# A change to a kernel

A Trainium2 kernel in raw Bass. Each change is traced through the code before it is run; then its result is given, and at the end why.

## The inputs

From the reference program:

~~~python
kernel_name = 'mk_xattn_ffn_d1_seqx_r4_ac5f2b'
~~~

The reference program's inputs, by name, type and shape:

~~~text
x: float32 [128, 128, 256]
ctx_1024: float32 [128, 128, 256]
L0_xattn_Wq: float32 [256, 256]
L0_xattn_bq: float32 [256]
L0_xattn_Wkv: float32 [256, 512]
L0_xattn_bkv: float32 [512]
L0_xattn_Wo: float32 [256, 256]
L0_xattn_bo: float32 [256]
L0_ffn_w_router: float32 [256]
L0_ffn_w_block: float32 [256, 256]
~~~

## The kernel

This version passes the check below.

~~~python
import math
from contextlib import ExitStack
import concourse.bass as bass
from concourse import mybir
def cross_attention_routed_ffn(
    nc: bass.Bass,
    x: bass.AP,
    ctx_in: bass.AP,
    w_q: bass.AP,
    b_q: bass.AP,
    w_kv: bass.AP,
    b_kv: bass.AP,
    w_o: bass.AP,
    b_o: bass.AP,
    w_router: bass.AP,
    w_block: bass.AP,
    out: bass.AP,
):
    f32 = mybir.dt.float32
    f32r = mybir.dt.float32r
    ALU = mybir.AluOpType
    ACT = mybir.ActivationFunctionType
    AX = mybir.AxisListType
    B, T, E = x.shape
    H = 16
    D = E // H
    P = 128
    C = E // P
    J = 4
    KEEP = int(T * 0.75)
    DROP = T - KEEP
    EPS = 1e-5
    LOWEST = -3.4028234663852886e38
    SCALE = 1.0 / D ** 0.5
    assert T == P and E == C * P and B % 16 == 0 and DROP % 8 == 0
    GROUP = 8
    R = 16
    CUBIC = 0.044715
    SLOPE = (2.0 / math.pi) ** 0.5
    ZW = E + 2
    ctx = ExitStack()
    with ctx:
        def sb(name, shape, dt=f32):
            return ctx.enter_context(nc.sbuf_tensor(name, shape, dt))
        def sem(name):
            return ctx.enter_context(nc.semaphore(name))
        x_sb = sb("x_sb", [P, R, E])
        c_sb = sb("c_sb", [P, 8, E])
        xhat = sb("xhat", [P, 4, E])
        t_hi = sb("t_hi", [P, 4, 2, C, 2 * T], f32r)
        t_lo = sb("t_lo", [P, 4, 2, C, 2 * T], f32r)
        q_raw = sb("q_raw", [P, 2, C, 2, T])
        q_eo = sb("q_eo", [P, 2, 2, C, 2, T])
        k_sb = sb("k_sb", [P, 2, C, 2 * T])
        v_sb = sb("v_sb", [P, 2, E])
        v_pad = sb("v_pad", [P, 2, H // 2, 3, D])
        e_sb = sb("e_sb", [P, 4, J, C, 2, T])
        o_sb = sb("o_sb", [P, 2, E])
        x1_sb = sb("x1_sb", [P, R, E])
        xt_sb = sb("xt_sb", [P, 2, E])
        z_sb = sb("z_sb", [P, R, ZW])
        g_sb = sb("g_sb", [P, 4, E])
        w_hi = {n: sb(f"w_{n}_hi", [P, C, E], f32r) for n in "qkv"}
        w_lo = {n: sb(f"w_{n}_lo", [P, C, E], f32r) for n in "qkv"}
        w_o_sb = sb("w_o_sb", [P, C, E])
        w_z_sb = sb("w_z_sb", [P, C, ZW])
        bq_sb = sb("bq_sb", [P, C])
        bk_sb = sb("bk_sb", [P, C])
        bv_sb = sb("bv_sb", [P, E])
        bo_sb = sb("bo_sb", [P, E])
        ident = sb("ident", [P, P])
        minus_mean = sb("minus_mean", [P, P])
        eps_sb = sb("eps_sb", [P, 2])
        minus_half = sb("minus_half", [P, 2])
        st1 = sb("st1", [P, 4, 6])
        mv1 = sb("mv1", [P, R, 2])
        neg_m1 = sb("neg_m1", [P, R])
        ve1 = sb("ve1", [P, R])
        rstd1 = sb("rstd1", [P, R])
        st2 = sb("st2", [P, 4, 6])
        mv2 = sb("mv2", [P, R, 2])
        ve2 = sb("ve2", [P, R])
        rstd2 = sb("rstd2", [P, R])
        neg_max = sb("neg_max", [P, 4, H])
        sums = sb("sums", [P, 4, H])
        recip = sb("recip", [P, 4, H])
        cand = sb("cand", [GROUP, T])
        top8 = sb("top8", [GROUP, 8])
        keep_row = sb("keep_row", [GROUP, T])
        half_keep = sb("half_keep", [P, 2, GROUP])
        drop_rstd = sb("drop_rstd", [P, 2, GROUP])
        alpha = sb("alpha", [P, 2, GROUP])
        beta = sb("beta", [P, 2, GROUP])
        raw = z_sb[:, :, :].rearrange("p b e -> p (b e)")
        raw_w, at = {}, 0
        for n in "qkv":
            raw_w[n] = raw[:, at:at + C * E].rearrange("p (c e) -> p c e", c=C)
            at += C * E
        ps_s = ctx.enter_context(nc.psum_tensor("ps_s", [P, J + 1, C, 2, T], f32))
        ps_t = ctx.enter_context(nc.psum_tensor("ps_t", [P, 512], f32))
        ps_a = ctx.enter_context(nc.psum_tensor("ps_a", [P, 512], f32))
        ps_q = ctx.enter_context(nc.psum_tensor("ps_q", [P, 512], f32))
        ps_attn, ps_v, ps_proj = ps_a[:, 0:E], ps_a[:, E:2 * E], ps_a[:, E:2 * E]
        ps_xt = ps_q[:, 0:E]
        ps_z = ps_t[:, 0:ZW]
        ps_fifth = ps_s[:, J, :, :, :].rearrange("p c q t -> p (c q t)")
        ps_cand, ps_keep, ps_mean = ps_fifth[0:GROUP, 0:T], ps_fifth[:, T:T + GROUP], ps_a[:, 0:ZW]
        def bank(b, j):
            return J if j == 0 and b % 2 == 1 else j
        def inputs_bank(b):
            return ps_a if b == 1 else ps_t
        def has(b):
            return 0 <= b < B
        def upto(b):
            return min(b + 1, B)
        def pair(b):
            return b % R // 2
        def landed(b):
            return b // R * 16 + 16
        x_in = [sem(f"x_in{i}") for i in range(8)]
        c_in = [sem(f"c_in{i}") for i in range(8)]
        stored = [sem(f"stored{i}") for i in range(8)]
        w_in = {n: sem(f"w_{n}_in") for n in "qkvoz"}
        qk_bias_in, vo_bias_in = sem("qk_bias_in"), sem("vo_bias_in")
        const_ready = sem("const_ready")
        mask_step = sem("mask_step")
        v_pad_zero = sem("v_pad_zero")
        bq_scaled = sem("bq_scaled")
        w_hi_ready = {n: sem(f"w_{n}_hi_ready") for n in "qkv"}
        w_lo_ready = {n: sem(f"w_{n}_lo_ready") for n in "qkv"}
        w_mean_mm, w_z_ready = sem("w_mean_mm"), sem("w_z_ready")
        st1_ready, mv1_ready, ve1_ready, rstd1_ready = sem("st1_r"), sem("mv1_r"), sem("ve1_r"), sem("rstd1_r")
        st2_ready, mv2_ready, ve2_ready, rstd2_ready = sem("st2_r"), sem("mv2_r"), sem("ve2_r"), sem("rstd2_r")
        xhat_ready = sem("xhat_ready")
        xb_ready = sem("xb_ready")
        t_mm = sem("t_mm")
        t_hi_ready = sem("t_hi_ready")
        t_lo_ready = sem("t_lo_ready")
        q_mm = sem("q_mm")
        q_raw_ready = sem("q_raw_ready")
        q_eo_zero = sem("q_eo_zero")
        q_eo_in = [sem(f"q_eo_in{i}") for i in range(2)]
        k_mm = sem("k_mm")
        k_ready = sem("k_ready")
        s_mm = [sem(f"s_mm{j}") for j in range(J)]
        max_ready = [sem(f"max_ready{j}") for j in range(J)]
        exp_ready = [sem(f"exp_ready{j}") for j in range(J)]
        recip_ready = sem("recip_ready")
        v_mm = sem("v_mm")
        v_ready = sem("v_ready")
        v_pad_ready = sem("v_pad_ready")
        a_mm = sem("a_mm")
        o_ready = sem("o_ready")
        o_mm = sem("o_mm")
        x1_ready = sem("x1_ready")
        xt_mm = sem("xt_mm")
        xt_ready = sem("xt_ready")
        z_mm = sem("z_mm")
        z_ready = sem("z_ready")
        square_ready = sem("square_ready")
        factor_ready = sem("factor_ready")
        cubic_ready = sem("cubic_ready")
        tanh_ready = sem("tanh_ready")
        gelu_ready, gelu_sum_ready = sem("gelu_ready"), sem("gelu_sum_ready")
        score_mm = sem("score_mm")
        cand_ready = sem("cand_ready")
        top_found = sem("top_found")
        top_dropped = sem("top_dropped")
        keep_row_ready = sem("keep_row_ready")
        keep_mm = sem("keep_mm")
        keep_col_ready = sem("keep_col_ready")
        beta_ready = sem("beta_ready")
        u_ready, u_act_ready = sem("u_ready"), sem("u_act_ready")
        square_act_ready, gelu_dve_ready = sem("square_act_ready"), sem("gelu_dve_ready")
        final_ready = sem("final_ready")
        block = ctx.enter_context(nc.Block())
        U_ON_ACT = tuple(range(B - 13, B - 8)) + tuple(range(B - 5, B))
        SQUARE_ON_ACT, GELU_ON_DVE = B - 5, B - 7
        def u_on_act(b):
            return sum(1 for n in U_ON_ACT if n <= b)
        @block.sync
        def _(sp):
            def load_x(b):
                if b % 2 == 0 and has(b):
                    if has(b - R):
                        sp.wait_ge(x1_ready, upto(b + 1 - R))
                    sp.dma_start(x_sb[:, b % R:b % R + 2, :],
                                 x[b:b + 2, :, :].rearrange("b t e -> t b e")).then_inc(x_in[pair(b)], 16)
            def load_c(b):
                if b % 2 == 0 and has(b):
                    if has(b - 8):
                        sp.wait_ge(t_mm, upto(b - 7))
                    sp.dma_start(c_sb[:, b % 8:b % 8 + 2, :],
                                 ctx_in[b:b + 2, :, :].rearrange("b t e -> t b e")).then_inc(c_in[pair(b)], 16)
            def store(b):
                if b % 2 == 0 and has(b):
                    sp.wait_ge(final_ready, upto(b + 1))
                    sp.dma_start(out[b:b + 2, :, :].rearrange("b t e -> t b e"),
                                 z_sb[:, b % R:b % R + 2, 0:E]).then_inc(stored[pair(b)], 16)
            def queries_even_odd(b):
                if b % 2 == 0 and has(b):
                    n = (b // 2) % 2
                    if b == 0:
                        sp.wait_ge(q_eo_zero, 1)
                    sp.wait_ge(q_raw_ready, upto(b + 1))
                    if has(b - 4):
                        sp.wait_ge(s_mm[J - 1], upto(b - 3))
                    for par in range(2):
                        for j in range(J):
                            rows = slice(32 * j + D * par, 32 * j + D * par + D)
                            sp.dma_start(q_eo[rows, n, par, :, :, :], q_raw[rows, n, :, :, :]).then_inc(q_eo_in[n], 16)
            load_x(0)
            sp.dma_start(raw_w["q"], w_q.rearrange("(c p) e -> p c e", p=P)).then_inc(w_in["q"], 16)
            load_c(0)
            sp.dma_start(raw_w["k"], w_kv[:, 0:E].rearrange("(c p) e -> p c e", p=P)).then_inc(w_in["k"], 16)
            load_x(2)
            with nc.allow_non_contiguous_dma(reason="vectors of 256 elements, once"):
                sp.dma_start(bq_sb[:, :], b_q.rearrange("(c p) -> p c", p=P)).then_inc(qk_bias_in, 16)
                sp.dma_start(bk_sb[:, :], b_kv[0:E].rearrange("(c p) -> p c", p=P)).then_inc(qk_bias_in, 16)
            load_c(2)
            load_x(4)
            sp.dma_start(raw_w["v"], w_kv[:, E:2 * E].rearrange("(c p) e -> p c e", p=P)).then_inc(w_in["v"], 16)
            load_c(4)
            load_x(6)
            sp.dma_start(w_z_sb[:, :, 0:E], w_block.rearrange("(c p) e -> p c e", p=P)).then_inc(w_in["z"], 16)
            with nc.allow_non_contiguous_dma(reason="a vector of 256 elements, once"):
                sp.dma_start(w_z_sb[:, :, E:E + 1], w_router.rearrange("(c p a) -> p c a", p=P, a=1)).then_inc(w_in["z"], 16)
            sp.dma_start(bv_sb[:, :], b_kv[E:2 * E].rearrange("(a e) -> a e", a=1).to_broadcast([P, E])).then_inc(vo_bias_in, 16)
            sp.dma_start(bo_sb[:, :], b_o.rearrange("(a e) -> a e", a=1).to_broadcast([P, E])).then_inc(vo_bias_in, 16)
            queries_even_odd(0)
            load_x(8)
            sp.dma_start(w_o_sb[:, :, :], w_o.rearrange("(c p) e -> p c e", p=P)).then_inc(w_in["o"], 16)
            load_c(6)
            load_x(10)
            load_x(12)
            queries_even_odd(2)
            for s in range(0, B + 18):
                queries_even_odd(s + 3)
                load_c(s + 8)
                store(s - 17)
                load_x(s + 13)
            for n in range(8):
                sp.wait_ge(stored[n], B)
        @block.tensor
        def _(pe):
            pe.wait_ge(const_ready, 1)
            for n in range(20):
                nc.tensor.transpose(ps_s[:, 0, 0, n % 2, :], ident[:, :], ident[:, :])
            def three_terms(dst, lhs, rhs):
                terms = [(a, b) for a, b in ((0, 0), (1, 0), (0, 1))]
                for c in range(C):
                    for n, (a, b) in enumerate(terms):
                        last = nc.tensor.matmul(dst, lhs(a, c), rhs(b, c), start=(c == 0 and n == 0),
                                                stop=(c == C - 1 and n == len(terms) - 1))
                return last
            def full_terms(dst, lhs, rhs):
                for c in range(C):
                    last = nc.tensor.matmul(dst, lhs(c), rhs(c), start=(c == 0), stop=(c == C - 1))
                return last
            def mean_of_block_weights():
                pe.wait_ge(w_in["z"], 32)
                pe.wait_ge(t_lo_ready, upto(1))
                full_terms(ps_mean, lambda c: minus_mean[:, :], lambda c: w_z_sb[:, c, :]).then_inc(w_mean_mm, 1)
            def scores(b):
                if not has(b):
                    return
                r2, h = (b // 2) % 2, b % 2
                if h == 0:
                    pe.wait_ge(q_eo_in[r2], (b // 4 + 1) * 128)
                    pe.wait_ge(k_ready, upto(b + 1))
                if has(b - 1):
                    pe.wait_ge(exp_ready[3], upto(b - 1))
                    pe.wait_ge(exp_ready[1], upto(b - 1))
                    pe.wait_ge(exp_ready[2], upto(b - 1))
                if has(b - 2):
                    pe.wait_ge(exp_ready[0], upto(b - 2))
                if b % GROUP == 5 and has(b - 13):
                    pe.wait_ge(cand_ready, upto(b - 13 + 7))
                if b % GROUP == 1 and has(b - 17):
                    pe.wait_ge(keep_col_ready, upto(b - 17 + 7))
                for c in range(C):
                    for j in range(J):
                        rows = slice(32 * j, 32 * j + 32)
                        mm = nc.tensor.matmul(ps_s[:, bank(b, j), c, :, :], k_sb[rows, r2, c, h * T:(h + 1) * T],
                                              q_eo[rows, r2, :, c, h, :], start=True, stop=True)
                        if c == C - 1:
                            mm.then_inc(s_mm[j], 1)
            def transpose_inputs(b):
                if not has(b):
                    return
                pe.wait_ge(xhat_ready, upto(b))
                if b % 2 == 0:
                    pe.wait_ge(c_in[pair(b)], landed(b))
                if has(b - 10):
                    pe.wait_ge(z_ready, upto(b - 10))
                elif b == 2:
                    pe.wait_ge(t_lo_ready, upto(0))
                elif b > 2:
                    pe.wait_ge(t_lo_ready, upto(b - 1))
                for kind in range(2):
                    for c in range(C):
                        src = (xhat[:, b % 4, c * P:(c + 1) * P] if kind == 0
                               else c_sb[:, b % 8, c * P:(c + 1) * P])
                        n = kind * C + c
                        mm = nc.tensor.transpose(inputs_bank(b)[:, n * T:(n + 1) * T], src, ident[:, :])
                mm.then_inc(t_mm, 1)
            def transpose_x1(b):
                if not has(b):
                    return
                pe.wait_ge(x1_ready, upto(b))
                if b % 2 == 1:
                    pe.wait_ge(k_ready, upto(b + 5))
                else:
                    pe.wait_ge(q_raw_ready, upto(b + 6))
                if not has(b + 6):
                    pe.wait_ge(xt_ready, upto(b - 1))
                for c in range(C):
                    mm = nc.tensor.transpose(ps_xt[:, c * T:(c + 1) * T], x1_sb[:, b % R, c * P:(c + 1) * P], ident[:, :])
                mm.then_inc(xt_mm, 1)
            def attention(b):
                if not has(b):
                    return
                pe.wait_ge(v_pad_ready, upto(b))
                if b == B - 2:
                    pe.wait_ge(v_ready, upto(b + 1))
                elif has(b - 1):
                    pe.wait_ge(x1_ready, upto(b - 1))
                for c in range(C):
                    for par in range(2):
                        for j in range(J):
                            mm = nc.tensor.matmul(ps_attn[32 * j:32 * j + 32, c * T:(c + 1) * T],
                                                  v_pad[:, b % 2, c * J + j, par:par + 2, :].rearrange("p a d -> p (a d)"),
                                                  e_sb[:, b % 4, j, c, par, :],
                                                  start=(par == 0), stop=(par == 1))
                mm.then_inc(a_mm, 1)
            def values(b):
                if not has(b):
                    return
                if b == 0:
                    pe.wait_ge(w_lo_ready["v"], 1)
                    pe.wait_ge(w_z_ready, 1)
                if b == B - 1:
                    pe.wait_ge(x1_ready, upto(b - 2))
                elif has(b - 1):
                    pe.wait_ge(o_ready, upto(b - 1))
                n, h = (b // 2) % 4, b % 2
                three_terms(ps_v,
                            lambda a, c: (t_hi, t_lo)[a][:, n, 1, c, h * T:(h + 1) * T],
                            lambda a, c: (w_hi, w_lo)[a]["v"][:, c, :]).then_inc(v_mm, 1)
            def block_product(b):
                if not has(b):
                    return
                pe.wait_ge(xt_ready, upto(b))
                pe.wait_ge(t_lo_ready, upto(b + 9))
                if has(b - 1) and not has(b + 9):
                    pe.wait_ge(z_ready, upto(b - 1))
                full_terms(ps_z,
                           lambda c: xt_sb[:, b % 2, c * T:(c + 1) * T],
                           lambda c: w_z_sb[:, c, :]).then_inc(z_mm, 1)
            def queries_or_keys(b, kind):
                if b % 2 or not has(b):
                    return
                w = "qk"[kind]
                if kind == 0:
                    pe.wait_ge(t_lo_ready, upto(b + 1))
                    if has(b - 7):
                        pe.wait_ge(xt_ready, upto(b - 7))
                    elif has(b - 2):
                        pe.wait_ge(k_ready, upto(b - 1))
                else:
                    pe.wait_ge(t_lo_ready, upto(b + 1))
                    if has(b - 6):
                        pe.wait_ge(xt_ready, upto(b - 6))
                    else:
                        pe.wait_ge(q_raw_ready, upto(b + 1))
                if b == 0:
                    pe.wait_ge(w_lo_ready[w], 1)
                for m in range(C):
                    mm = three_terms(ps_q[:, m * 2 * T:(m + 1) * 2 * T],
                                     lambda a, c: (w_hi, w_lo)[a][w][:, c, m * P:(m + 1) * P],
                                     lambda a, c: (t_hi, t_lo)[a][:, (b // 2) % 4, kind, c, :])
                mm.then_inc((q_mm, k_mm)[kind], 2)
            def projection(b):
                if not has(b):
                    return
                pe.wait_ge(o_ready, upto(b))
                pe.wait_ge(v_ready, upto(b + 1))
                if b == 0:
                    pe.wait_ge(w_in["o"], 16)
                full_terms(ps_proj,
                           lambda c: o_sb[:, b % 2, c * T:(c + 1) * T],
                           lambda c: w_o_sb[:, c, :]).then_inc(o_mm, 1)
            def candidates(b):
                if b % GROUP == 0 and has(b):
                    pe.wait_ge(z_ready, upto(b + 7))
                    pe.wait_ge(exp_ready[0], upto(b + 11))
                    r = b % R
                    nc.tensor.transpose(ps_cand, z_sb[:, r:r + GROUP, E], ident[:, :]).then_inc(score_mm, 8)
            def keep_columns(b):
                if b % GROUP == 0 and has(b):
                    pe.wait_ge(keep_row_ready, upto(b + 7))
                    pe.wait_ge(exp_ready[0], upto(b + 15))
                    nc.tensor.transpose(ps_keep, keep_row[:, :], ident[0:GROUP, 0:GROUP]).then_inc(keep_mm, 8)
            transpose_inputs(0)
            transpose_inputs(1)
            queries_or_keys(0, 0)
            transpose_inputs(2)
            queries_or_keys(0, 1)
            transpose_inputs(3)
            scores(0)
            transpose_inputs(4)
            queries_or_keys(2, 0)
            mean_of_block_weights()
            transpose_inputs(5)
            scores(1)
            transpose_inputs(6)
            queries_or_keys(2, 1)
            values(0)
            queries_or_keys(4, 0)
            attention(0)
            for s in range(2, B - 1):
                scores(s)
                transpose_inputs(s + 5)
                values(s - 1)
                queries_or_keys(s + 2, 1)
                queries_or_keys(s + 3, 0)
                keep_columns(s - 16)
                candidates(s - 12)
                projection(s - 2)
                block_product(s - 4)
                transpose_x1(s - 3)
                attention(s - 1)
            scores(B - 1)
            values(B - 2)
            projection(B - 3)
            block_product(B - 5)
            transpose_x1(B - 4)
            values(B - 1)
            attention(B - 2)
            keep_columns(B - 16)
            transpose_x1(B - 3)
            block_product(B - 4)
            projection(B - 2)
            attention(B - 1)
            transpose_x1(B - 2)
            projection(B - 1)
            block_product(B - 3)
            transpose_x1(B - 1)
            block_product(B - 2)
            block_product(B - 1)
            candidates(B - 8)
            keep_columns(B - 8)
        @block.scalar
        def _(act):
            def weights_high(n):
                act.wait_ge(w_in[n], 16)
                nc.scalar.activation(w_hi[n][:, :, :], raw_w[n], ACT.Copy,
                                     scale=SCALE if n == "q" else 1.0).then_inc(w_hi_ready[n], 1)
            def exps(b, j):
                if not has(b):
                    return
                act.wait_ge(max_ready[j], upto(b))
                if j == 3 and has(b - 4):
                    act.wait_ge(a_mm, upto(b - 4))
                for c in range(C):
                    for par in range(2):
                        h = c * 2 * J + 2 * j + par
                        last = nc.scalar.activation(e_sb[:, b % 4, j, c, par, :], ps_s[:, bank(b, j), c, par, :], ACT.Exp,
                                                    bias=neg_max[:, b % 4, h:h + 1],
                                                    accum_out=sums[:, b % 4, h:h + 1])
                last.then_inc(exp_ready[j], 1)
            def inputs_high(b):
                if has(b):
                    act.wait_ge(t_mm, upto(b))
                    if has(b - 8):
                        act.wait_ge(v_mm, upto(b - 8))
                    n, h = (b // 2) % 4, b % 2
                    nc.scalar.copy(t_hi[:, n, :, :, h * T:(h + 1) * T].rearrange("p k c t -> p (k c) t"),
                                   inputs_bank(b)[:, :].rearrange("p (n t) -> p n t", t=T)).then_inc(t_hi_ready, 1)
            def attention_copy(b):
                if has(b):
                    act.wait_ge(a_mm, upto(b))
                    if has(b - 2):
                        act.wait_ge(o_mm, upto(b - 2))
                    nc.scalar.copy(o_sb[:, b % 2, :], ps_attn).then_inc(o_ready, 1)
            def gelu_square(b):
                act.wait_ge(z_ready, upto(b))
                if b - 4 < GELU_ON_DVE:
                    act.wait_ge(gelu_ready, upto(b - 4))
                else:
                    act.wait_ge(gelu_dve_ready, b - 4 - GELU_ON_DVE + 1)
                nc.scalar.activation(g_sb[:, b % 4, :], z_sb[:, b % R, 0:E], ACT.Square).then_inc(square_act_ready, 1)
            def unprocessed(b):
                g, k, r = (b // GROUP) % 2, b % GROUP, b % R
                act.wait_ge(beta_ready, upto(b))
                act.wait_ge(xt_mm, upto(b))
                nc.scalar.activation(x1_sb[:, r, :], x1_sb[:, r, :], ACT.Identity, bias=beta[:, g, k:k + 1],
                                     scale=alpha[:, g, k:k + 1]).then_inc(u_act_ready, 1)
            def gelu_tanh(b):
                if has(b):
                    act.wait_ge(cubic_ready, upto(b))
                    nc.scalar.activation(g_sb[:, b % 4, :], g_sb[:, b % 4, :], ACT.Tanh, scale=SLOPE).then_inc(tanh_ready, 1)
            weights_high("q")
            weights_high("k")
            inputs_high(0)
            inputs_high(1)
            inputs_high(2)
            weights_high("v")
            inputs_high(3)
            exps(0, 3)
            inputs_high(4)
            exps(0, 2)
            inputs_high(5)
            exps(0, 1)
            exps(0, 0)
            exps(1, 3)
            inputs_high(6)
            exps(1, 2)
            exps(1, 1)
            exps(1, 0)
            for s in range(2, B):
                attention_copy(s - 2)
                gelu_tanh(s - 7)
                inputs_high(s + 5)
                exps(s, 3)
                exps(s, 2)
                exps(s, 1)
                exps(s, 0)
            attention_copy(B - 2)
            gelu_square(B - 5)
            gelu_tanh(B - 7)
            gelu_square(B - 4)
            attention_copy(B - 1)
            gelu_tanh(B - 6)
            for b in range(B - 13, B - 8):
                unprocessed(b)
            gelu_tanh(B - 5)
            gelu_square(B - 3)
            gelu_tanh(B - 4)
            gelu_square(B - 2)
            gelu_tanh(B - 3)
            gelu_square(B - 1)
            gelu_tanh(B - 2)
            gelu_tanh(B - 1)
            for b in range(B - 5, B):
                unprocessed(b)
        @block.vector
        def _(dve):
            nc.vector.memset(v_pad[:, :, :, :, :], 0.0).then_inc(v_pad_zero, 1)
            def weights_low(n):
                dve.wait_ge(w_hi_ready[n], 1)
                nc.vector.scalar_tensor_tensor(w_lo[n][:, :, :], raw_w[n], SCALE if n == "q" else 1.0,
                                               w_hi[n][:, :, :].bitcast(f32), ALU.mult,
                                               ALU.subtract).then_inc(w_lo_ready[n], 1)
            def centre_block_weights():
                dve.wait_ge(w_mean_mm, 1)
                for c in range(C):
                    last = nc.vector.tensor_tensor(w_z_sb[:, c, :], w_z_sb[:, c, :], ps_mean, ALU.add)
                last.then_inc(w_z_ready, 1)
            def maxima(b, j):
                if not has(b):
                    return
                dve.wait_ge(s_mm[j], upto(b))
                nc.vector.tensor_reduce(neg_max[:, b % 4, :].rearrange("p (c j q) -> p j c q", c=C, j=J)[:, j, :, :],
                                        ps_s[:, bank(b, j), :, :, :], AX.X, ALU.max, negate=True).then_inc(max_ready[j], 1)
            def x1_transposed(b):
                if has(b):
                    dve.wait_ge(xt_mm, upto(b))
                    if has(b - 2):
                        dve.wait_ge(z_mm, upto(b - 2))
                    nc.vector.tensor_copy(xt_sb[:, b % 2, :], ps_xt).then_inc(xt_ready, 1)
            def residual(b):
                if has(b):
                    dve.wait_ge(o_mm, upto(b))
                    dve.wait_ge(xb_ready, upto(b))
                    nc.vector.tensor_tensor(x1_sb[:, b % R, :], ps_proj, x_sb[:, b % R, :],
                                            ALU.add).then_inc(x1_ready, 1)
            def stats2(b):
                if has(b):
                    dve.wait_ge(x1_ready, upto(b))
                    nc.vector.bn_stats(st2[:, b % 4, :], x1_sb[:, b % R, :]).then_inc(st2_ready, 1)
            def aggregate2(b):
                if has(b):
                    dve.wait_ge(st2_ready, upto(b))
                    nc.vector.bn_aggr(mv2[:, b % R, :], st2[:, b % 4, :]).then_inc(mv2_ready, 1)
            def stats1(b):
                if has(b):
                    if b % 2 == 0:
                        dve.wait_ge(x_in[pair(b)], landed(b))
                    nc.vector.bn_stats(st1[:, b % 4, :], x_sb[:, b % R, :]).then_inc(st1_ready, 1)
            def aggregate1(b):
                if has(b):
                    dve.wait_ge(st1_ready, upto(b))
                    nc.vector.bn_aggr(mv1[:, b % R, :], st1[:, b % 4, :]).then_inc(mv1_ready, 1)
            def inverse_sums(b):
                if has(b):
                    dve.wait_ge(exp_ready[0], upto(b))
                    nc.vector.reciprocal(recip[:, b % 4, :], sums[:, b % 4, :]).then_inc(recip_ready, 1)
            def inputs_low(b):
                if has(b):
                    n, h = (b // 2) % 4, b % 2
                    dve.wait_ge(t_hi_ready, upto(b))
                    part = (slice(None), n, slice(None), slice(None), slice(h * T, (h + 1) * T))
                    nc.vector.tensor_tensor(t_lo[part].rearrange("p k c t -> p (k c) t"),
                                            inputs_bank(b)[:, :].rearrange("p (n t) -> p n t", t=T),
                                            t_hi[part].rearrange("p k c t -> p (k c) t").bitcast(f32),
                                            ALU.subtract).then_inc(t_lo_ready, 1)
            def queries(b):
                if b % 2 == 0 and has(b):
                    dve.wait_ge(q_mm, upto(b + 1))
                    if has(b - 4):
                        dve.wait_ge(q_eo_in[(b // 2) % 2], b // 4 * 128)
                    if b == 0:
                        dve.wait_ge(qk_bias_in, 32)
                        nc.vector.tensor_scalar(bq_sb[:, :], bq_sb[:, :], SCALE, None, ALU.mult).then_inc(bq_scaled, 1)
                        dve.wait_ge(bq_scaled, 1)
                    nc.vector.tensor_tensor(q_raw[:, (b // 2) % 2, :, :, :].rearrange("p c b t -> p c (b t)"),
                                            ps_q[:, :].rearrange("p (c t) -> p c t", c=C),
                                            bq_sb[:, :].rearrange("p (c a) -> p c a", a=1).to_broadcast([P, C, 2 * T]),
                                            ALU.add).then_inc(q_raw_ready, 2)
            def keys(b):
                if b % 2 == 0 and has(b):
                    dve.wait_ge(k_mm, upto(b + 1))
                    if has(b - 4):
                        dve.wait_ge(s_mm[J - 1], upto(b - 3))
                    if b == 0:
                        dve.wait_ge(qk_bias_in, 32)
                    nc.vector.tensor_tensor(k_sb[:, (b // 2) % 2, :, :],
                                            ps_q[:, :].rearrange("p (c t) -> p c t", c=C),
                                            bk_sb[:, :].rearrange("p (c a) -> p c a", a=1).to_broadcast([P, C, 2 * T]),
                                            ALU.add).then_inc(k_ready, 2)
            def values_and_bias(b):
                if has(b):
                    dve.wait_ge(v_mm, upto(b))
                    if b == 0:
                        dve.wait_ge(vo_bias_in, 32)
                    if has(b - 2):
                        dve.wait_ge(v_pad_ready, upto(b - 2))
                    nc.vector.tensor_tensor(v_sb[:, b % 2, :], ps_v, bv_sb[:, :], ALU.add).then_inc(v_ready, 1)
            def product_scaled(b):
                if has(b):
                    dve.wait_ge(z_mm, upto(b))
                    dve.wait_ge(rstd2_ready, upto(b))
                    if b % 2 == 0 and has(b - R):
                        dve.wait_ge(stored[pair(b)], landed(b - R))
                    if b == 0:
                        dve.wait_ge(w_lo_ready["v"], 1)
                    nc.vector.tensor_scalar(z_sb[:, b % R, :], ps_z, rstd2[:, b % R:b % R + 1], None,
                                            ALU.mult).then_inc(z_ready, 1)
            def gelu_product(b):
                dve.wait_ge(tanh_ready, upto(b))
                nc.vector.scalar_tensor_tensor(z_sb[:, b % R, 0:E], g_sb[:, b % 4, :], 1.0, z_sb[:, b % R, 0:E],
                                               ALU.add, ALU.mult).then_inc(gelu_dve_ready, 1)
            def router(b, step):
                if b % GROUP or not has(b):
                    return
                if step == 0:
                    dve.wait_ge(score_mm, upto(b + 7))
                    nc.vector.tensor_scalar(cand[:, :], ps_cand[:, ::-1], -1.0, None, ALU.mult).then_inc(cand_ready, 8)
                elif step <= 8:
                    rnd, replace = divmod(step - 1, 2)
                    if replace:
                        dve.wait_ge(top_found, b + 2 * rnd + 2)
                        nc.vector.match_replace(cand[:, :], top8[:, :], cand[:, :], LOWEST).then_inc(top_dropped, 2)
                    else:
                        if rnd == 0:
                            dve.wait_ge(cand_ready, b + 8)
                        else:
                            dve.wait_ge(top_dropped, b + 2 * rnd)
                        nc.vector.max(top8[:, :], cand[:, :]).then_inc(top_found, 2)
                elif step == 9:
                    dve.wait_ge(top_dropped, b + 8)
                    if has(b - 1):
                        dve.wait_ge(keep_mm, b)
                    nc.vector.tensor_scalar(keep_row[:, ::-1], cand[:, :], LOWEST, None, ALU.is_gt).then_inc(keep_row_ready, 8)
                elif step == 10:
                    dve.wait_ge(keep_mm, b + 8)
                    dve.wait_ge(rstd2_ready, b + 8)
                    g, r = (b // GROUP) % 2, b % R
                    nc.vector.scalar_tensor_tensor(drop_rstd[:, g, :], ps_keep, -1.0, rstd2[:, r:r + GROUP], ALU.add, ALU.mult)
                    nc.vector.tensor_scalar(half_keep[:, g, :], ps_keep, 0.5, None, ALU.mult).then_inc(keep_col_ready, 8)
            def final(b):
                if has(b):
                    if b in U_ON_ACT:
                        dve.wait_ge(u_act_ready, u_on_act(b))
                    else:
                        dve.wait_ge(u_ready, b + 1 - u_on_act(b))
                    if b < GELU_ON_DVE:
                        dve.wait_ge(gelu_ready, upto(b))
                    else:
                        dve.wait_ge(gelu_dve_ready, b - GELU_ON_DVE + 1)
                    k, r = b % GROUP, b % R
                    nc.vector.scalar_tensor_tensor(z_sb[:, r, 0:E], z_sb[:, r, 0:E], half_keep[:, (b // GROUP) % 2, k:k + 1],
                                                   x1_sb[:, r, :], ALU.mult, ALU.add).then_inc(final_ready, 1)
            for b in range(2):
                stats1(b)
                aggregate1(b)
            weights_low("q")
            for b in range(2, 4):
                stats1(b)
                aggregate1(b)
            weights_low("k")
            inputs_low(0)
            inputs_low(1)
            for b in range(4, 6):
                stats1(b)
                aggregate1(b)
            queries(0)
            inputs_low(2)
            keys(0)
            weights_low("v")
            inputs_low(3)
            maxima(0, 3)
            maxima(0, 2)
            maxima(0, 1)
            maxima(0, 0)
            inputs_low(4)
            queries(2)
            for b in range(6, 8):
                stats1(b)
                aggregate1(b)
            inputs_low(5)
            centre_block_weights()
            maxima(1, 3)
            maxima(1, 2)
            maxima(1, 1)
            maxima(1, 0)
            inverse_sums(0)
            inputs_low(6)
            keys(2)
            values_and_bias(0)
            for b in range(8, 10):
                stats1(b)
                aggregate1(b)
            queries(4)
            for s in range(2, B):
                x1_transposed(s - 4)
                if s >= 4:
                    stats1(s + 10)
                aggregate2(s - 3)
                router(s - 15, 6)
                if s >= 4:
                    aggregate1(s + 10)
                maxima(s, 3)
                maxima(s, 2)
                inputs_low(s + 5)
                values_and_bias(s - 1)
                inverse_sums(s - 1)
                maxima(s, 1)
                queries(s + 3)
                router(s - 16, 10)
                router(s - 14, 5)
                router(s - 15, 7)
                router(s - 13, 2)
                router(s - 12, 0)
                keys(s + 2)
                residual(s - 2)
                maxima(s, 0)
                if s == B - 1:
                    values_and_bias(B - 1)
                router(s - 12, 1)
                router(s - 13, 3)
                final(s - 16)
                stats2(s - 2)
                router(s - 15, 8)
                product_scaled(s - 4)
                router(s - 13, 4)
                router(s - 15, 9)
                if s < 4:
                    for b in range(2 * s + 6, 2 * s + 8):
                        stats1(b)
                        aggregate1(b)
            x1_transposed(B - 4)
            aggregate2(B - 3)
            inverse_sums(B - 1)
            router(B - 16, 10)
            x1_transposed(B - 3)
            product_scaled(B - 4)
            gelu_product(B - 7)
            residual(B - 2)
            stats2(B - 2)
            aggregate2(B - 2)
            final(B - 16)
            final(B - 15)
            x1_transposed(B - 2)
            gelu_product(B - 6)
            residual(B - 1)
            stats2(B - 1)
            aggregate2(B - 1)
            product_scaled(B - 3)
            x1_transposed(B - 1)
            final(B - 14)
            gelu_product(B - 5)
            product_scaled(B - 2)
            final(B - 13)
            final(B - 12)
            gelu_product(B - 4)
            product_scaled(B - 1)
            final(B - 11)
            for step in range(9):
                router(B - 8, step)
            router(B - 8, 9)
            gelu_product(B - 3)
            router(B - 8, 10)
            gelu_product(B - 2)
            gelu_product(B - 1)
            final(B - 10)
            final(B - 9)
            for b in range(B - 8, B):
                final(b)
        @block.gpsimd
        def _(pool):
            nc.gpsimd.memset(ident[:, :], 0.0).then_inc(mask_step, 1)
            nc.gpsimd.memset(eps_sb[:, :], EPS).then_inc(mask_step, 1)
            nc.gpsimd.memset(minus_half[:, :], -0.5).then_inc(mask_step, 1)
            nc.gpsimd.memset(w_z_sb[:, :, E + 1:E + 2], 0.0).then_inc(mask_step, 1)
            nc.gpsimd.memset(minus_mean[:, :], -1.0 / E).then_inc(mask_step, 1)
            pool.wait_ge(mask_step, 5)
            nc.gpsimd.affine_select(out=ident[:, :], in_=ident[:, :], compare_op=ALU.not_equal, fill=1.0, base=0,
                                    pattern=[[-1, P]], channel_multiplier=1).then_inc(const_ready, 1)
            nc.gpsimd.memset(q_eo[:, :, :, :, :, :], 0.0).then_inc(q_eo_zero, 1)
            pool.wait_ge(v_pad_zero, 1)
            def rstd1_of_pair(b):
                if b % 2 == 0 and has(b):
                    r = slice(b % R, b % R + 2)
                    pool.wait_ge(mv1_ready, upto(b + 1))
                    nc.gpsimd.tensor_tensor(ve1[:, r], mv1[:, r, 1], eps_sb[:, :], ALU.add).then_inc(ve1_ready, 2)
                    nc.gpsimd.tensor_scalar(neg_m1[:, r], mv1[:, r, 0], -1.0, None, ALU.mult)
                    pool.wait_ge(ve1_ready, upto(b + 1))
                    nc.gpsimd.tensor_tensor(rstd1[:, r], ve1[:, r], minus_half[:, :], ALU.pow).then_inc(rstd1_ready, 2)
            def normalise(b):
                if has(b):
                    r = b % R
                    pool.wait_ge(rstd1_ready, upto(b))
                    if has(b - 4):
                        pool.wait_ge(t_mm, upto(b - 4))
                    nc.gpsimd.tensor_scalar(xhat[:, b % 4, :], x_sb[:, r, :], neg_m1[:, r:r + 1], rstd1[:, r:r + 1],
                                            ALU.add, ALU.mult).then_inc(xhat_ready, 1)
            def input_and_bias(b):
                if has(b):
                    pool.wait_ge(xhat_ready, upto(b))
                    if b == 0:
                        pool.wait_ge(vo_bias_in, 32)
                    nc.gpsimd.tensor_tensor(x_sb[:, b % R, :], x_sb[:, b % R, :], bo_sb[:, :],
                                            ALU.add).then_inc(xb_ready, 1)
            def values_over_sums(b):
                if has(b):
                    pool.wait_ge(recip_ready, upto(b))
                    pool.wait_ge(v_ready, upto(b))
                    if has(b - 2):
                        pool.wait_ge(a_mm, upto(b - 2))
                    nc.gpsimd.tensor_tensor(v_pad[:, b % 2, :, 0:3:2, :],
                                            v_sb[:, b % 2, :].rearrange("p (g q d) -> p g q d", q=2, d=D),
                                            recip[:, b % 4, :].rearrange("p (g q a) -> p g q a", q=2, a=1)
                                            .to_broadcast([P, H // 2, 2, D]),
                                            ALU.mult).then_inc(v_pad_ready, 1)
            def rstd2_of_pair(b):
                if b % 2 == 0 and has(b):
                    r = slice(b % R, b % R + 2)
                    pool.wait_ge(mv2_ready, upto(b + 1))
                    nc.gpsimd.tensor_tensor(ve2[:, r], mv2[:, r, 1], eps_sb[:, :], ALU.add).then_inc(ve2_ready, 2)
                    pool.wait_ge(ve2_ready, upto(b + 1))
                    nc.gpsimd.tensor_tensor(rstd2[:, r], ve2[:, r], minus_half[:, :], ALU.pow).then_inc(rstd2_ready, 2)
            def rstd2_of_one(b):
                pool.wait_ge(mv2_ready, upto(b))
                nc.gpsimd.tensor_tensor(ve2[:, b % R:b % R + 1], mv2[:, b % R:b % R + 1, 1], eps_sb[:, 0:1], ALU.add).then_inc(ve2_ready, 1)
                pool.wait_ge(ve2_ready, upto(b))
                nc.gpsimd.tensor_tensor(rstd2[:, b % R:b % R + 1], ve2[:, b % R:b % R + 1], minus_half[:, 0:1],
                                        ALU.pow).then_inc(rstd2_ready, 1)
            def gelu_square(b):
                if has(b):
                    pool.wait_ge(z_ready, upto(b))
                    if has(b - 4):
                        pool.wait_ge(gelu_ready, upto(b - 4))
                    nc.gpsimd.tensor_tensor(g_sb[:, b % 4, :], z_sb[:, b % R, 0:E], z_sb[:, b % R, 0:E],
                                            ALU.mult).then_inc(square_ready, 1)
            def gelu_factor(b):
                if has(b):
                    if b < SQUARE_ON_ACT:
                        pool.wait_ge(square_ready, upto(b))
                    else:
                        pool.wait_ge(square_act_ready, b - SQUARE_ON_ACT + 1)
                    nc.gpsimd.tensor_scalar(g_sb[:, b % 4, :], g_sb[:, b % 4, :], CUBIC, 1.0,
                                            ALU.mult, ALU.add).then_inc(factor_ready, 1)
            def gelu_cubic(b):
                if has(b):
                    pool.wait_ge(factor_ready, upto(b))
                    nc.gpsimd.tensor_tensor(g_sb[:, b % 4, :], g_sb[:, b % 4, :], z_sb[:, b % R, 0:E],
                                            ALU.mult).then_inc(cubic_ready, 1)
            def gelu_sum(b):
                if has(b):
                    pool.wait_ge(tanh_ready, upto(b))
                    nc.gpsimd.tensor_scalar(g_sb[:, b % 4, :], g_sb[:, b % 4, :], 1.0, 1.0,
                                            ALU.add, ALU.mult).then_inc(gelu_sum_ready, 1)
            def gelu_product(b):
                if has(b):
                    pool.wait_ge(gelu_sum_ready, upto(b))
                    nc.gpsimd.tensor_tensor(z_sb[:, b % R, 0:E], g_sb[:, b % 4, :], z_sb[:, b % R, 0:E],
                                            ALU.mult).then_inc(gelu_ready, 1)
            def scale_and_shift(b):
                if b % GROUP == 0 and has(b):
                    g, r = (b // GROUP) % 2, b % R
                    pool.wait_ge(keep_col_ready, upto(b + 7))
                    nc.gpsimd.tensor_tensor(beta[:, g, :], drop_rstd[:, g, :], mv2[:, r:r + GROUP, 0], ALU.mult)
                    nc.gpsimd.tensor_scalar(alpha[:, g, :], drop_rstd[:, g, :], -1.0, 1.0, ALU.mult, ALU.add).then_inc(beta_ready, 8)
            def unprocessed(b):
                if has(b):
                    g, k, r = (b // GROUP) % 2, b % GROUP, b % R
                    pool.wait_ge(beta_ready, upto(b))
                    pool.wait_ge(xt_mm, upto(b))
                    nc.gpsimd.tensor_scalar(x1_sb[:, r, :], x1_sb[:, r, :], alpha[:, g, k:k + 1], beta[:, g, k:k + 1],
                                            ALU.mult, ALU.add).then_inc(u_ready, 1)
            rstd1_of_pair(0)
            normalise(0)
            normalise(1)
            rstd1_of_pair(2)
            normalise(2)
            normalise(3)
            rstd1_of_pair(4)
            normalise(4)
            normalise(5)
            input_and_bias(0)
            input_and_bias(1)
            rstd1_of_pair(6)
            normalise(6)
            normalise(7)
            input_and_bias(2)
            input_and_bias(3)
            values_over_sums(0)
            rstd1_of_pair(8)
            for s in range(2, 4):
                values_over_sums(s - 1)
                normalise(s + 6)
                input_and_bias(2 * s)
                input_and_bias(2 * s + 1)
                rstd1_of_pair(2 * s + 6)
            normalise(10)
            for s in range(4, B):
                normalise(s + 7)
                rstd1_of_pair(s + 9)
                rstd2_of_pair(s - 4)
                gelu_square(s - 5)
                values_over_sums(s - 1)
                scale_and_shift(s - 16)
                unprocessed(s - 16)
                gelu_factor(s - 5)
                gelu_sum(s - 7)
                input_and_bias(s + 4)
                gelu_cubic(s - 5)
                gelu_product(s - 7)
            rstd2_of_pair(B - 4)
            gelu_factor(B - 5)
            scale_and_shift(B - 16)
            values_over_sums(B - 1)
            gelu_cubic(B - 5)
            unprocessed(B - 16)
            unprocessed(B - 15)
            rstd2_of_one(B - 2)
            gelu_factor(B - 4)
            gelu_cubic(B - 4)
            unprocessed(B - 14)
            rstd2_of_one(B - 1)
            gelu_factor(B - 3)
            gelu_cubic(B - 3)
            gelu_factor(B - 2)
            gelu_cubic(B - 2)
            gelu_factor(B - 1)
            gelu_cubic(B - 1)
            scale_and_shift(B - 8)
            for b in range(B - 8, B - 5):
                unprocessed(b)
_INS = ["x", "ctx_1024", "L0_xattn_Wq", "L0_xattn_bq", "L0_xattn_Wkv", "L0_xattn_bkv", "L0_xattn_Wo", "L0_xattn_bo",
        "L0_ffn_w_router", "L0_ffn_w_block"]
def kernel(**inputs):
    import numpy as _np
    import concourse.bacc as _bacc
    from concourse import mybir as _mybir
    from concourse.bass_utils import run_bass_kernel_spmd as _run
    nc = _bacc.Bacc("TRN2", target_bir_lowering=False, num_devices=1)
    arrays, args = {}, []
    for name in _INS:
        a = _np.ascontiguousarray(inputs[name])
        arrays[f"in_{name}"] = a
        args.append(nc.dram_tensor(f"in_{name}", a.shape, _mybir.dt.from_np(a.dtype), kind="ExternalInput").ap())
    shape = inputs["x"].shape
    args.append(nc.dram_tensor("out", shape, _mybir.dt.float32, kind="ExternalOutput").ap())
    cross_attention_routed_ffn(nc, *args)
    r = _run(nc, [arrays], core_ids=[0])
    return r.results[0]["out"]
~~~

## The check

Each version is built for the chip and then run in the instruction-level simulator with its race detector on. The run must end, and the outputs must be finite and agree with the reference within bounds. A version can fail by a data race, a semaphore race, a deadlock, NaN or inf, wrong values, a read of memory that it has not written, or a refusal by the build. The simulator fills memory that was never written with NaN and refuses most reads of bytes that still belong to an earlier tile.

## Change 1, to the kernel above

~~~diff
--- before.py
+++ after.py
@@ -261,23 +261,18 @@
                 pe.wait_ge(w_in["z"], 32)
                 pe.wait_ge(t_lo_ready, upto(1))
                 full_terms(ps_mean, lambda c: minus_mean[:, :], lambda c: w_z_sb[:, c, :]).then_inc(w_mean_mm, 1)
+            def pair_ready(b):
+                if b % 2 == 0 and has(b):
+                    pe.wait_ge(q_eo_in[(b // 2) % 2], (b // 4 + 1) * 128)
+                    pe.wait_ge(k_ready, upto(b + 1))
             def scores(b):
                 if not has(b):
                     return
                 r2, h = (b // 2) % 2, b % 2
-                if h == 0:
-                    pe.wait_ge(q_eo_in[r2], (b // 4 + 1) * 128)
-                    pe.wait_ge(k_ready, upto(b + 1))
+                if b == 0:
+                    pair_ready(b)
                 if has(b - 1):
-                    pe.wait_ge(exp_ready[3], upto(b - 1))
                     pe.wait_ge(exp_ready[1], upto(b - 1))
-                    pe.wait_ge(exp_ready[2], upto(b - 1))
-                if has(b - 2):
-                    pe.wait_ge(exp_ready[0], upto(b - 2))
-                if b % GROUP == 5 and has(b - 13):
-                    pe.wait_ge(cand_ready, upto(b - 13 + 7))
-                if b % GROUP == 1 and has(b - 17):
-                    pe.wait_ge(keep_col_ready, upto(b - 17 + 7))
                 for c in range(C):
                     for j in range(J):
                         rows = slice(32 * j, 32 * j + 32)
@@ -285,6 +280,11 @@
                                               q_eo[rows, r2, :, c, h, :], start=True, stop=True)
                         if c == C - 1:
                             mm.then_inc(s_mm[j], 1)
+            def router_bank_free(b):
+                if b % GROUP == 5 and has(b - 13):
+                    pe.wait_ge(cand_ready, upto(b - 13 + 7))
+                if b % GROUP == 1 and has(b - 17):
+                    pe.wait_ge(keep_col_ready, upto(b - 17 + 7))
             def transpose_inputs(b):
                 if not has(b):
                     return
@@ -417,6 +417,7 @@
             queries_or_keys(2, 1)
             values(0)
             queries_or_keys(4, 0)
+            pair_ready(2)
             attention(0)
             for s in range(2, B - 1):
                 scores(s)
@@ -427,8 +428,10 @@
                 keep_columns(s - 16)
                 candidates(s - 12)
                 projection(s - 2)
+                pair_ready(s + 1)
                 block_product(s - 4)
                 transpose_x1(s - 3)
+                router_bank_free(s + 1)
                 attention(s - 1)
             scores(B - 1)
             values(B - 2)
@@ -738,20 +741,21 @@
                 if s >= 4:
                     stats1(s + 10)
                 aggregate2(s - 3)
+                router(s - 13, 2)
+                router(s - 14, 4)
                 router(s - 15, 6)
+                router(s - 16, 8)
                 if s >= 4:
                     aggregate1(s + 10)
                 maxima(s, 3)
                 maxima(s, 2)
+                router(s - 16, 9)
+                values_and_bias(s - 1)
                 inputs_low(s + 5)
-                values_and_bias(s - 1)
                 inverse_sums(s - 1)
                 maxima(s, 1)
                 queries(s + 3)
                 router(s - 16, 10)
-                router(s - 14, 5)
-                router(s - 15, 7)
-                router(s - 13, 2)
                 router(s - 12, 0)
                 keys(s + 2)
                 residual(s - 2)
@@ -760,12 +764,11 @@
                     values_and_bias(B - 1)
                 router(s - 12, 1)
                 router(s - 13, 3)
+                router(s - 14, 5)
+                router(s - 15, 7)
                 final(s - 16)
                 stats2(s - 2)
-                router(s - 15, 8)
                 product_scaled(s - 4)
-                router(s - 13, 4)
-                router(s - 15, 9)
                 if s < 4:
                     for b in range(2 * s + 6, 2 * s + 8):
                         stats1(b)
~~~

### Trace

1. The hunks in order.
 - PE, new `pair_ready(b)`: holds the `q_eo_in` and `k_ready` waits. `scores(b)` calls it only for b = 0.
 - PE `scores`: drops the waits on `exp_ready[3]` and `exp_ready[2]` of b-1, on `exp_ready[0]` of b-2, and the two router-bank waits. Keeps `exp_ready[1]` of b-1. PSUM banks 0 to 4 of `ps_s` are concerned.
 - PE, new `router_bank_free(b)`: takes the `cand_ready` and `keep_col_ready` waits.
 - PE prologue: `pair_ready(2)` before `attention(0)`.
 - PE loop: `pair_ready(s + 1)` before `block_product(s - 4)`, and `router_bank_free(s + 1)` before `attention(s - 1)`.
 - DVE loop, first half: steps 2, 4 and 8 go to the top, beside step 6, step 9 goes after `maxima(s, 2)` with index s-16, and `values_and_bias` goes before `inputs_low`.
 - DVE loop, second half: steps 5 and 7 come here; the old calls of 8, 4 and 9 are gone. `cand`, `top8`, `keep_row`, `top_found`, `top_dropped`, `keep_row_ready` are concerned.

2. Do all even pairs still get their wait? b = 0 goes through `scores(0)`, and b = 2 through `pair_ready(2)`. Then s = 3 gives b = 4, and so on up to s = B-3, giving b = B-2 (B is a multiple of 16). s = B-2 gives B-1, which is odd and does nothing. Every even b is covered before its `scores(b)`, and odd b follows the even one on PE.

3. Can `pair_ready` block too early? Take b = 2: it needs `q_eo_in[1]` >= 128 and `k_ready` >= 4. The second is already required by `queries_or_keys(4, 0)` through `pe.wait_ge(k_ready, upto(b - 1))`. The first needs `q_raw_ready` >= 4 from DVE `queries(2)`, whose `q_mm` comes from `queries_or_keys(2, 0)`, earlier on PE. For s = 3, b = 4: `q_eo_in[0]` >= 256; SP issues it after `s_mm[3]` >= 2 and `q_raw_ready` >= 6. `k_ready` >= 6 comes from DVE `keys(4)` in trip 2, after `k_mm` from PE trip 2. In a middle trip, `keys(s + 1)` sits in DVE trip s-1, which needs no PE work after `projection(s - 2)`. No cycle.

4. Does the single `exp_ready[1]` wait cover the four banks? ACT issues `exps(s, 3)`, `exps(s, 2)`, `exps(s, 1)`, `exps(s, 0)`. The Trainium skill's PSUM page says the ScalarE queue is strict FIFO. The kernel also uses this order when `inverse_sums` waits only on `exp_ready[0]` for sums of all four j. So `exp_ready[1]` >= b follows j = 3 and j = 2 of b-1 and j = 0 of b-2. Bank for j = 0 alternates 0 and 4 by `bank`, so `exps(b-1, 0)` reads the other bank. DVE's reads in `maxima` precede each exp through `max_ready[j]`. This closes for b = 1 (exps(0, 1) comes before exps(0, 0)) and for later b.

5. Are the bank 4 router areas still guarded? `candidates(0)` runs at s = 12; the first odd scores afterwards is b = 13, and `router_bank_free(13)` runs at the end of trip 12, waiting `cand_ready` >= 8. DVE step 0 runs in trip 12 after `queries(15)`, whose product PE issued earlier in trip 12. For `keep_columns(0)` at s = 16, `router_bank_free(17)` waits `keep_col_ready` >= 8; DVE step 10 runs in trip 16. Both waits come before the writing scores, with no dependence on `attention(s - 1)` in those DVE prefixes. This closes.

6. Does moving `values_and_bias(s - 1)` before `inputs_low(s + 5)` make a cycle? It waits on `v_mm` from `values(s - 1)`, which needs `o_ready` from `attention_copy(s - 2)`. That needs `a_mm` of trip s-1 and `o_mm` of s-4. PE does not need `t_lo` of s+5 before `values(s - 1)`. No cycle.

7. Router schedule for a group base g, by hand. New trips: g+12 runs 0 and 1; g+13 runs 2 and 3; g+14 runs 4 and 5; g+15 runs 6 and 7; g+16 runs 8, 9 and 10. For g = 0, trip 16: step 8 waits `top_found` >= 8 and lifts `top_dropped` to 8; step 9 waits that and lifts `keep_row_ready` to 8. PE `keep_columns(0)` in trip 16 waits `keep_row_ready` >= 8. PE work before it needs `xt_ready` of s-4, which `x1_transposed(s - 4)` gives at the head of DVE trip 16. Step 10 follows `keep_mm`. The interior trips are sound, and the next group first writes `cand` in trip 20.

8. Does the last in-loop group get all its steps? Before the change, steps 8 and 9 had index s-15, so g = B-16 met them at s = B-1, the last trip of `for s in range(2, B)`. Now their index is s-16. At s = B-1 that is B-17, which `if b % GROUP` rejects; the largest base reached is B-24. Base B-16 would need s = B, which is outside the range.

9. Does the code after the loop supply them? The lines are `x1_transposed(B - 4)`, `aggregate2(B - 3)`, `inverse_sums(B - 1)`, `router(B - 16, 10)`. The diff adds nothing there. The later `for step in range(9): router(B - 8, step)` and `router(B - 8, 9)` serve base B-8 only. So `router(B - 16, 8)` and `router(B - 16, 9)` are never issued.

10. The consequence in counts. Completed groups up to B-24 leave `keep_row_ready` = B-16 and `keep_mm` = B-16. PE's tail reaches `keep_columns(B - 16)` and waits `keep_row_ready` >= `upto(B - 9)` = B-8. DVE reaches `router(B - 16, 10)` and waits `keep_mm` >= B-8, which only that PE transpose can give. The next increment of `keep_row_ready` is `router(B - 8, 9)`, behind the blocked DVE instruction. PE and DVE wait for ever; ACT, GpSimd and SP then starve, since `stored` never reaches B.

11. Could something fail before that? Steps 3 to 7 found every changed access ordered before the tail, and no instruction has a new operand form. B = 16 changes nothing: base 0 would need s = 16.

12. Weighing: the missing steps 8 and 9 for base B-16 block on every schedule, and no earlier race or illegal operand was found. The forecast is a deadlock between DVE's `keep_mm` wait and PE's `keep_row_ready` wait in the tail.

Verdict before the run: it deadlocks (chance of passing: 2 in 100).

### Result

The version deadlocked.

~~~text
DeadlockException: Deadlock detected!
simulate(): machine quiescent with 7 timeline(s) still parked — deadlock:
  Core 0: DVE waits for PE, PE waits for DVE.
  Core 0: DVE is stuck at I-18785 (EventSemaphore, just before kernel.py:683): keep_mm (Sem198) is 112 and must be >= 120. PE I-9819 (Matmult, kernel.py:403) would add 8, but comes 1 instruction after I-9818, where PE is stuck; 1 more instruction would add to it.
  Core 0: PE is stuck at I-9818 (EventSemaphore, just before kernel.py:403): keep_row_ready (Sem197) is 112 and must be >= 120. DVE I-18871 (TensorScalarPtr, kernel.py:678) would add 8, but comes 60 instructions after I-18785, where DVE is stuck.
  Core 0: ACT is stuck at I-13582 (EventSemaphore, just before kernel.py:495): z_ready (Sem186) is 124 and must be >= 125. DVE I-18794 (TensorScalarPtr, kernel.py:651) would add 1, but comes 6 instructions after I-18785, where DVE is stuck; 3 more instructions would add to it.
  Core 0: PL is stuck at I-22362 (TensorTensor, kernel.py:907): keep_col_ready (Sem199) is 112 and must be >= 120. DVE I-18787 (TensorScalarPtr, kernel.py:684) would add 8, but comes 2 instructions after I-18785, where DVE is stuck; 1 more instruction would add to it.
  Core 0: SP is stuck at I-1058 (DMACopy, kernel.py:198): final_ready (Sem205) is 112 and must be >= 114. DVE I-18806 (TensorScalarPtr, kernel.py:696) would add 1, but comes 13 instructions after I-18785, where DVE is stuck; 15 more instructions would add to it.
~~~

## Trying a fix

Step 10 of the trace names this deadlock, and steps 8 and 9 its source. With B = 128, `keep_mm` and `keep_row_ready` both stop at 112 and need 120. The tail must issue `router(B - 16, 8)` and `router(B - 16, 9)` before `router(B - 16, 10)`.

~~~diff
--- before.py
+++ after.py
@@ -777,4 +777,6 @@
             aggregate2(B - 3)
             inverse_sums(B - 1)
+            router(B - 16, 8)
+            router(B - 16, 9)
             router(B - 16, 10)
             x1_transposed(B - 3)
~~~

Step 7 for base 112 runs in trip B-1 and lifts `top_found` to 120. Tail step 8 then lifts `top_dropped` to 120, and step 9 finds `keep_mm` at 112 and lifts `keep_row_ready` to 120. That frees `keep_columns(B - 16)` and step 10. Base B-8 keeps its own calls, so no count doubles. The remaining risk is a race in the tail that the deadlock hid, though the tail order otherwise matches the passing version. Chance of passing: 94 in 100.

The patched version passed the check.

The run confirms that the two added calls cure the deadlock and that no race hid behind it in the simulator; the patched version was not run on a chip. The patch takes back no part of the change and adds no wait beyond those that steps 8 and 9 carry. In the tail the two steps stand next to each other, with no other DVE work between them. They could stand anywhere after the loop, in order and ahead of `router(B - 16, 10)`.

## Why change 1 failed

The rule comes from the code's counts and each engine's program order: a call whose index is shifted one trip later in a fixed range loses its last iteration, and where that iteration does work it has to be issued elsewhere, in the last trip or in the tail. Step 4 was shifted too, but the call it lost, for B-14, returns at once, since B-14 is not a group base. Before the change, index `s - 15` reached base B-16 in the last trip. Both steps were missing work, not only missing signals. A chip would hang too, since these waits can never be met. Not run on a chip.

The trace in hindsight. The forecast was right. Step 8 decided it, with steps 9 and 10: "At s = B-1 that is B-17" is 111 with B = 128.

Step 5 is false in "after `queries(15)`, whose product PE issued earlier in trip 12": 15 is odd, so both `queries(15)` and `queries_or_keys(15, 0)` return at once. The closing stands, because `candidates(0)` precedes the wait.

Step 10 gives the wrong reason in "SP then starve, since `stored` never reaches B": SP is parked earlier, at its wait on `final_ready` before a store.

The pass of the patched version agrees with the conclusions of steps 4 to 6, in the simulator only.

To carry over. When a call in a software-pipelined loop is shifted to a later trip, compute its index at the loop's last trip and check that the last trip or the code after the loop issues the iteration that fell off, unless that call does nothing. Do this for each shifted step, especially where a later step in the tail waits on it through another engine.
